# Latent attention between two half-weighted routed-LoRA feed-forward steps, over four batches

A Trainium2 kernel in raw Bass, and a series of changes to it. Each change is traced through the code, then its result is given.

Each engine loops over four batches, and each batch runs a routed-LoRA layer, a latent attention over 16 head pairs and the routed-LoRA layer again, all updating `x_sb`. The attention is a software pipeline of 80 slots, five per pair: in slot u the tensor engine computes scores, the vector engine takes row maxima, the scalar engine exponentiates into the four-deep ring `prob`, and gpsimd scales the rows in place one slot later. Three slots after its scores a slot is transposed through PSUM and copied to the ring `probT`, from which `pv` accumulates a pair into `o_ps` in three groups. The pair is then split into `oT_hi` and `oT_lo`, and `output` multiplies two pairs into `out_ps`, which the vector engine adds to `x_sb`. Every hand-over between engines is a counted semaphore, with 80 counts per batch for slots, 48 for `pv_done` and 32 for `y_ps` and `y_added`.

## The inputs

The reference program's inputs, by name, type and shape:

~~~text
L0_attn_hidden_states: float32 [4, 512, 512]
L0_attn_w_q_down: float32 [512, 192]
L0_attn_w_q_up_nope: float32 [192, 4096]
L0_attn_w_q_up_rope: float32 [192, 2048]
L0_attn_w_kv_down: float32 [512, 64]
L0_attn_w_k_rope: float32 [512, 64]
L0_attn_w_uk: float32 [4096, 64]
L0_attn_w_uv: float32 [4096, 64]
L0_attn_w_out: float32 [4096, 512]
L0_ffn_W_base: float32 [512, 512]
L0_ffn_b_base: float32 [512]
L0_ffn_lora_A: float32 [16, 8, 512]
L0_ffn_lora_B: float32 [16, 512, 8]
L0_ffn_router_W: float32 [16, 512]
L0_ffn_router_b: float32 [16]
L0_ffn_domain_prior: float32 [16]
L0_ffn_active: int32 [4]
~~~

## The kernel

This version passes the check below. Parts that the changes do not touch are left out, as marked.

~~~python
from contextlib import ExitStack
import numpy as np
import concourse.bass as bass
from concourse import mybir
F32 = mybir.dt.float32
F32R = mybir.dt.float32r
BF16 = mybir.dt.bfloat16
I32 = mybir.dt.int32
ALU = mybir.AluOpType
ACT = mybir.ActivationFunctionType
AX = mybir.AxisListType.X
P = 128
NB, S, D = 4, 512, 512
ST = S // P
KC = D // P
H = 32
QL, KVL, DN, DR, DV = 192, 64, 128, 64, 128
HD = KVL + DR
HALF = DR // 2
NE, R = 4, 8
NZ = NE * R
EPS_LN = 1e-5
EPS_PRIOR = 1e-12
LORA_SCALE = 16.0 / 8.0
SCORE_SCALE = float(np.float32(1.0) / np.sqrt(np.float32(DN + DR)))
MASKED = -1e30
PAIRS = H // 2
OH = D // 2
W0 = OH + NZ + NE
WB = W0 + OH
DC = QL + KVL + DR
UNITS = 5
BODY_PAIRS = 4
BODY = UNITS * BODY_PAIRS
BODIES = PAIRS // BODY_PAIRS
MEMBERS = (
    ((0, 3, 0),),
    ((1, 3, 0),),
    ((0, 2, 0), (0, 0, 384)),
    ((1, 2, 0), (1, 0, 384)),
    ((0, 1, 0), (1, 1, 256)),
)
RING = 4
T_LAG = 3
PV_SLOT = {0: 0, 2: 1, 3: 2}
PV_GROUP = (0, 0, 1, 1, 2)
ACT_BANKS = (0, 2, 4)
ACT_COPIES = (1, 1, 2, 2, 3)
DVE_COPIES = (0, 1, 1, 2, 2)
_INS = ["L0_attn_hidden_states", "L0_attn_w_q_down", "L0_attn_w_q_up_nope", "L0_attn_w_q_up_rope",
        "L0_attn_w_kv_down", "L0_attn_w_k_rope", "L0_attn_w_uk", "L0_attn_w_uv", "L0_attn_w_out",
        "L0_ffn_W_base", "L0_ffn_b_base", "L0_ffn_lora_A", "L0_ffn_lora_B", "L0_ffn_router_W",
        "L0_ffn_router_b", "L0_ffn_domain_prior", "L0_ffn_active"]
def rope_tables():
    f = np.float32
    freqs = f(1.0) / f(10000.0) ** (np.arange(0, DR, 2, dtype=f) / f(DR))
# ... lines 57 to 63 left out
def build(nc, hidden, w_q_down, w_q_up_nope, w_q_up_rope, w_kv_down, w_k_rope, w_uk, w_uv, w_out,
          W_base, b_base, lora_A, lora_B, router_W, router_b, domain_prior, active,
          rope_cos, rope_sin, out):
    with ExitStack() as ctx:
        def sem(name):
            return ctx.enter_context(nc.semaphore(name))
# ... lines 70 to 100 left out
        def columns(at, n):
            return small[:, at:at + n]
# ... lines 103 to 154 left out
        Y = [ctx.enter_context(nc.psum_tensor(f"Y{i}", [P, 2, 512], F32)) for i in range(2)]
        X = [ctx.enter_context(nc.psum_tensor(f"X{i}", [P, 512], F32)) for i in range(2)]
        Z = [ctx.enter_context(nc.psum_tensor(f"Z{i}", [P, 512], F32)) for i in range(2)]
        score_ps, probT_ps = X, Z
        o_ps, out_ps, q_ps, qT_ps = Y[0][:, 0, :], Y[0][:, 1, :], Y[1][:, 0, :], Y[1][:, 1, :]
        def f32(t):
            return t.bitcast(F32)
# ... lines 162 to 176 left out
        GATHERED = 5 * NE + 1
        def loop(eng, start, end):
            return nc.Fori(start, end, engines=(eng.engine,), hint_back_edge=True)
        def rounds(eng, n, body):
            body(0)
            with loop(eng, 1, n) as i:
                body(i)
        def first(i):
            return isinstance(i, int) and i == 0
        with nc.Block() as block:
# ... lines 187 to 229 left out
            @block.gpsimd
            def _(pool):
                pool.memset(ident[:], 0.0).then_inc(ident_set, 1)
                pool.memset(causal[:], 0.0).then_inc(ident_set, 1)
                pool.memset(ones, 1.0)
                pool.memset(minus_half, -0.5)
                pool.memset(up_nat[:], 0.0).then_inc(up_zeroed, 1)
                pool.wait_ge(ident_set, 2)
                pool.affine_select(out=ident[:], in_=ident[:], compare_op=ALU.not_equal, fill=1.0, base=0,
                                   pattern=[[-1, P]], channel_multiplier=1).then_inc(ident_set, 1)
                pool.affine_select(out=causal[:], in_=causal[:], compare_op=ALU.is_ge, fill=MASKED, base=0,
                                   pattern=[[-1, P]], channel_multiplier=1).then_inc(masks_set, 1)
                pool.wait_ge(ident_set, 3)
                pool.tensor_copy(ident_bf[:], ident[:]).then_inc(masks_set, 1)
            @block.scalar
            def _(act):
                act.dma_start(cos_sb[:], rope_cos).then_inc(tables_in, 16)
                act.dma_start(sin_sb[:], rope_sin).then_inc(tables_in, 16)
                act.dma_start(down_nat[:, :, 0:QL], w_q_down.rearrange("(c p) n -> p c n", p=P)).then_inc(down_in, 16)
                act.dma_start(down_nat[:, :, QL:QL + KVL],
                              w_kv_down.rearrange("(c p) n -> p c n", p=P)).then_inc(down_in, 16)
                act.dma_start(down_nat[:, :, QL + KVL:DC],
                              w_k_rope.rearrange("(c p) n -> p c n", p=P)).then_inc(down_in, 16)
                act.dma_start(uk_sb[:], w_uk.rearrange("(h d) r -> d h r", d=DN)).then_inc(qside_in, 16)
                act.dma_start(rope_a[:], w_q_up_rope[0:P, :].rearrange("q (h d) -> q h d", d=DR)).then_inc(qside_in, 16)
                for j in range(2):
                    act.dma_start(rope_bb[64 * j:64 * j + 64, :, :],
                                  w_q_up_rope[P:QL, :].rearrange("q (h d) -> q h d", d=DR)).then_inc(qside_in, 16)
                for c in range(KC):
                    act.wait_ge(ffnT_ps, c + 1)
                    nc.scalar.activation(wb_hi[:, c, 0:OH], Y[c % 2][:, 0, 0:OH], ACT.Copy)
                    nc.scalar.activation(wb_hi[:, c, W0:WB], Y[c % 2][:, 0, OH:D], ACT.Copy)
                    nc.scalar.activation(wb_hi[:, c, OH:W0], Y[c % 2][:, 1, 0:NZ + NE], ACT.Copy).then_inc(ffn_hi, 1)
                act.wait_ge(upT_ps, 1)
                nc.scalar.activation(lora_up[:], Z[0][:], ACT.Copy).then_inc(up_hi, 1)
                act.wait_ge(down_in, 48)
                nc.scalar.activation(wd_hi[:], down_nat[:], ACT.Copy).then_inc(down_hi_set, 1)
                act.wait_ge(qside_in, 64)
                nc.scalar.activation(wq1_hi[:, :, KVL:HD], rope_a[:], ACT.Copy)
                nc.scalar.activation(wq2[:, :, KVL:HD], rope_bb[:], ACT.Copy).then_inc(rope_hi_set, 1)
                def query_hi(g):
                    act.wait_ge(nopeT_ps, g + 1)
                    nc.scalar.activation(nopeT_a[:], X[0][:].rearrange("p (h q) -> p h q", h=4),
                                         ACT.Copy).then_inc(nopeTa_set, 1)
                    act.wait_ge(fold_ps, g + 1)
                    nc.scalar.activation(wq1_hi[:, bass.ds(4 * g, 4), 0:KVL],
                                         Z[1][:, 0:256].rearrange("p (h r) -> p h r", h=4), ACT.Copy)
                    nc.scalar.activation(wq2[:, bass.ds(4 * g, 4), 0:KVL],
                                         Z[1][:, 256:512].rearrange("p (h r) -> p h r", h=4),
                                         ACT.Copy).then_inc(fold_hi, 1)
                rounds(act, G4, query_hi)
                act.wait_ge(fold_lo, G4)
                def output_hi(i):
                    for j in range(2):
                        act.wait_ge(outw_ps, 2 * i + j + 1)
                        nc.scalar.activation(wo_hi[:, bass.ds(4 * i + 2 * j, 2), :], Y[j][:],
                                             ACT.Copy).then_inc(outw_hi, 1)
                rounds(act, G4 // 2, output_hi)
                act.wait_ge(prior_eps, 1)
                nc.scalar.activation(prior_row, prior_raw[:], ACT.Ln).then_inc(prior_ln, 1)
# ... lines 290 to 339 left out
                        for h in range(4):
                            c = 64 * (h % 2)
                            last = nc.tensor.matmul(Y[j][c:c + 64, h // 2, :], uv_nat[j][:, h, :],
                                                    wout_nat[j][:, h, :], start=True, stop=True,
                                                    tile_position=(0, c))
                        last.then_inc(outw_ps, 1)
                rounds(pe, G4 // 2, fold_output)
            @block.vector
            def _(dve):
                nc.vector.memset(f32(cq_lo[64:P, 1, :]), 0.0)
                dve.wait_ge(gather_in, 16 * GATHERED)
                dve.wait_ge(up_zeroed, 1)
                for j in range(2):
                    nc.vector.tensor_copy(up_nat[:, :, 64 * j:64 * j + NZ], up_b[:].rearrange("p c e r -> p c (e r)"))
                    last = nc.vector.tensor_copy(up_nat[:, :, 64 * j + NZ:64 * j + NZ + 1], bias_nat[:].unsqueeze(2))
                last.then_inc(up_filled, 1)
                nc.vector.tensor_scalar(prior_raw[:], prior_raw[:], EPS_PRIOR, None, ALU.add).then_inc(prior_eps, 1)
                for c in range(KC):
                    dve.wait_ge(ffn_hi, c + 1)
                    nc.vector.tensor_tensor(wb_lo[:, c, 0:OH], Y[c % 2][:, 0, 0:OH], f32(wb_hi[:, c, 0:OH]), ALU.subtract)
                    nc.vector.tensor_tensor(wb_lo[:, c, W0:WB], Y[c % 2][:, 0, OH:D], f32(wb_hi[:, c, W0:WB]),
                                            ALU.subtract)
                    nc.vector.tensor_tensor(wb_lo[:, c, OH:W0], Y[c % 2][:, 1, 0:NZ + NE], f32(wb_hi[:, c, OH:W0]),
                                            ALU.subtract).then_inc(ffn_lo, 1)
                dve.wait_ge(up_hi, 1)
                nc.vector.tensor_tensor(lora_up[64:P, :], Z[0][64:P, :], f32(lora_up[64:P, :]),
                                        ALU.subtract).then_inc(up_lo, 1)
                dve.wait_ge(down_hi_set, 1)
                nc.vector.tensor_tensor(wd_lo[:], down_nat[:], f32(wd_hi[:]), ALU.subtract)
# ... lines 369 to 371 left out
                def query_lo(g):
# ... lines 373 to 380 left out
                    nc.vector.tensor_tensor(wq2[64:P, heads, 0:KVL],
                                            Z[1][64:P, 256:512].rearrange("p (h r) -> p h r", h=4),
                                            f32(wq2[64:P, heads, 0:KVL]), ALU.subtract).then_inc(fold_lo, 1)
                rounds(dve, G4, query_lo)
                def output_lo(i):
                    for j in range(2):
                        dve.wait_ge(outw_hi, 2 * i + j + 1)
                        pairs = bass.ds(4 * i + 2 * j, 2)
                        nc.vector.tensor_tensor(wo_lo[:, pairs, :], Y[j][:], f32(wo_hi[:, pairs, :]),
                                                ALU.subtract).then_inc(outw_lo, 1)
                rounds(dve, G4 // 2, output_lo)
                dve.wait_ge(prior_ln, 1)
                nc.vector.tensor_tensor(prior_row, prior_row, router_row[:], ALU.add).then_inc(prior_done, 1)
        stats_set, aggr_set, xn_set = sem("stats_set"), sem("aggr_set"), sem("xn_set")
        var_set, rough_set = sem("var_set"), sem("rough_set")
        newton_set, rstd_set = sem("newton_set"), sem("rstd_set")
        xT_ps, xT_hi_set, xT_lo_set = sem("xT_ps"), sem("xT_hi_set"), sem("xT_lo_set")
        ffn_ps, logit_set, max_set, logit_exp_set = sem("ffn_ps"), sem("logit_set"), sem("max_set"), sem("logit_exp_set")
        sum_inv_set, alpha_set, za_set = sem("sum_inv_set"), sem("alpha_set"), sem("za_set")
        zT_ps, zT_hi_set, zT_lo_set = sem("zT_ps"), sem("zT_hi_set"), sem("zT_lo_set")
        y_done, x_updated, z_static = sem("y_done"), sem("x_updated"), sem("z_static")
        x_out = [sem(f"x_out{t}") for t in range(ST)]
        down_ps, down_set, k_cos_set, k_rot_set = sem("down_ps"), sem("down_set"), sem("k_cos_set"), sem("k_rot_set")
        ckT_ps, ckT_hi, ckT_lo = sem("ckT_ps"), sem("ckT_hi"), sem("ckT_lo")
        scores_ps, neg_max_set, prob_set = sem("scores_ps"), sem("neg_max_set"), sem("prob_set")
        inv_sum_set, prob_scaled, probT_done = sem("inv_sum_set"), sem("prob_scaled"), sem("probT_done")
        probT_by_act, probT_by_dve = sem("probT_by_act"), sem("probT_by_dve")
        pv_done = sem("pv_done")
        oT_hi_set, oT_lo_set = sem("oT_hi_set"), sem("oT_lo_set")
        q_done, q_lat_set, q_rot_set, q_tok_set = sem("q_done"), sem("q_lat_set"), sem("q_rot_set"), sem("q_tok_set")
        qT_done, qT_hi_set, qT_lo_set = sem("qT_done"), sem("qT_hi_set"), sem("qT_lo_set")
        y_ps, y_added = sem("y_ps"), sem("y_added")
        def attention(b, slot_work, tail):
            for u in range(BODY):
                slot_work(0, u)
            with loop(b[1], 1, BODIES - 1) as g:
                for u in range(BODY):
                    slot_work(g, u)
            for u in range(BODY + tail):
                slot_work(BODIES - 1, u)
        def known(g, u, least):
            return not isinstance(g, int) or BODY * g + u >= least
        def within(g, u, most):
            return not isinstance(g, int) or BODY * g + u <= most
        def output_reads(b, g, p):
            if p % 2 == 1:
                return 32 * b + 4 * output_index(g, p) + ST
            return 32 * b + 4 * output_index(g, p - 1) + ST
        def output_index(g, p):
            return (BODY_PAIRS // 2) * g + (p - 3) // 2
        def copy_probT(eng, do, b, g, v):
            pair = 16 * b + BODY_PAIRS * g + v // UNITS
            eng.wait_ge(probT_done, 80 * b + BODY * g + v + 1)
            if known(g, v, RING):
                w = v - RING
                eng.wait_ge(pv_done, 3 * (16 * b + BODY_PAIRS * g + w // UNITS) + PV_GROUP[w % UNITS] + 1)
            if eng.engine == nc.scalar.engine:
                do.activation(probT[v % RING][:], probT_ps[v % 2][:], ACT.Copy).then_inc(probT_by_act, 1)
            else:
                do.tensor_copy(probT[v % RING][:], probT_ps[v % 2][:]).then_inc(probT_by_dve, 1)
        SLOTS = UNITS * PAIRS
        LAST_PAIR = PAIRS - 1
        with nc.Block() as block:
            @block.sync
            def _(sp):
                def sequence(b, last):
                    for t in range(ST):
                        sp.wait_ge(x_updated, 8 * b + 4 + t + 1)
                        sp.dma_start(out[bass.ds(b, 1), t * P:(t + 1) * P, :].rearrange("a p d -> (a p) d"),
                                     x_sb[:, t, :]).then_inc(x_out[t], 16)
                    for t in range(ST):
                        sp.wait_ge(x_out[t], 16 * (b + 1))
                        if not last:
                            sp.dma_start(x_sb[:, t, :], hidden[bass.ds(b + 1, 1), t * P:(t + 1) * P, :]
                                         .rearrange("a p d -> (a p) d")).then_inc(x_in[t], 16)
                with loop(sp, 0, NB - 1) as b:
                    sequence(b, False)
                sequence(NB - 1, True)
            @block.gpsimd
            def _(pool):
                def z_constants(after=None):
                    if after is not None:
                        pool.wait_ge(y_added, after)
                    for i in range(2):
                        pad = ident[:, 0:2 * (63 - NZ)].rearrange("p (a z) -> p a z", a=2)
                        nc.gpsimd.tensor_tensor(za[i][:, :, NZ + 1:64], pad, pad, ALU.subtract)
                        nc.gpsimd.tensor_tensor(za[i][:, :, NZ], ones, ones, ALU.mult)
                        last = nc.gpsimd.tensor_tensor(zT_lo[i][:], ident[:], ident[:], ALU.subtract)
                    last.then_inc(z_static, 1)
                def rough_deviations(two):
                    pool.wait_ge(var_set, two + 1)
                    nc.gpsimd.tensor_tensor(rough[:], var_eps[:], minus_half, ALU.pow).then_inc(rough_set, 1)
                z_constants()
                with loop(pool, 0, NB) as b:
                    for two in range(4):
                        rough_deviations(6 * b + two)
                    def halves(n, half):
                        m = 32 * b + 2 * n + half
                        pool.wait_ge(q_rot_set, m + 1)
                        rot = q_tok[:, :, :, KVL:HD].rearrange("p t h (k f) -> p (t h) k f", k=2)
                        nc.gpsimd.tensor_tensor(rot, rot, q_sin[:, :, ::-1, :], ALU.add).then_inc(q_tok_set, 1)
                    halves(0, 0)
                    halves(0, 1)
                    def work(g, u):
                        if known(g, u, 1) and within(g, u, SLOTS):
                            v = u - 1
                            n = 80 * b + BODY * g + v
                            pool.wait_ge(inv_sum_set, n + 1)
                            for m, (_, i, c) in enumerate(MEMBERS[v % UNITS]):
                                w = (i + 1) * P
                                last = nc.gpsimd.tensor_tensor(prob[v % RING][:, c:c + w], prob[v % RING][:, c:c + w],
                                                               inv_sum[:, v % RING, m:m + 1].broadcast_to([P, w]),
                                                               ALU.mult)
                            last.then_inc(prob_scaled, 1)
                        if u % UNITS in (0, 2) and within(g, u, UNITS * LAST_PAIR - 1):
                            halves(BODY_PAIRS * g + u // UNITS + 1, (u % UNITS) // 2)
                    attention((b, pool), work, 1)
                    z_constants(32 * (b + 1))
                    for two in range(4, 6):
                        rough_deviations(6 * b + two)
            @block.tensor
            def _(pe):
                def transpose_x(m, t):
                    pe.wait_ge(xn_set, m + 1)
                    for c in range(KC):
                        last = nc.tensor.transpose(X[t % 2][:, c * P:(c + 1) * P],
                                                   xn[t % 2][:, c * P:(c + 1) * P], ident[:])
                    last.then_inc(xT_ps, 1)
                def ffn(b, which):
                    def main(t):
                        m, f = 12 * b + 8 * which + t, 8 * b + 4 * which + t
                        pe.wait_ge(xT_hi_set, m + 1)
                        pe.wait_ge(xT_lo_set, m + 1)
                        if t >= 2:
                            pe.wait_ge(x_updated, f - 1)
                        for c in range(KC):
                            for j, (xt, w) in enumerate(((xT_hi, wb_hi), (xT_hi, wb_lo), (xT_lo, wb_hi))):
                                for half, (a, z) in enumerate(((0, W0), (W0, WB))):
                                    last = nc.tensor.matmul(Y[t % 2][:, half, 0:z - a], xt[t % 2][:, c, :], w[:, c, a:z],
                                                            start=(c == 0 and j == 0), stop=(c == KC - 1 and j == 2))
                        last.then_inc(ffn_ps, 1)
                    def lora(t):
                        f = 8 * b + 4 * which + t
                        pe.wait_ge(za_set, f + 1)
                        nc.tensor.transpose(Z[t % 2][:, 0:P], za[t % 2][:].rearrange("p a z -> p (a z)"),
                                            ident[:]).then_inc(zT_ps, 1)
                        pe.wait_ge(zT_hi_set, f + 1)
                        pe.wait_ge(zT_lo_set, f + 1)
                        for j, zt in enumerate((zT_hi, zT_lo)):
                            for half in range(2):
                                last = nc.tensor.matmul(Y[t % 2][:, half, 0:OH], zt[t % 2][:],
                                                        lora_up[:, half * OH:(half + 1) * OH],
                                                        start=False, stop=(j == 1), skip_group_check=True)
                        last.then_inc(y_done, 1)
                    transpose_x(12 * b + 8 * which, 0)
                    for t in range(ST):
                        if t + 1 < ST:
                            transpose_x(12 * b + 8 * which + t + 1, t + 1)
                        main(t)
                        if t:
                            lora(t - 1)
                    lora(ST - 1)
# ... lines 543 to 599 left out
                def scores(b, g, u):
                    n = 80 * b + BODY * g + u
                    pair = 16 * b + BODY_PAIRS * g + u // UNITS
                    if u % UNITS == 0:
                        pe.wait_ge(qT_hi_set, 2 * pair + 2)
                        pe.wait_ge(qT_lo_set, 2 * pair + 2)
                    if known(g, u, 2):
                        pe.wait_ge(prob_set, n - 1)
# ... lines 608 to 633 left out
                def pv(b, g, p, group):
# ... lines 635 to 639 left out
                    if group == 0 and known(g, UNITS * p, UNITS):
                        pe.wait_ge(oT_hi_set, pair)
                        pe.wait_ge(oT_lo_set, pair)
                    where = {}
                    for k in banks:
                        for h, i, c in MEMBERS[k]:
                            where[i, h] = (probT[(UNITS * p + k) % RING], c)
                    for i in sorted({i for i, _ in where}, reverse=True):
                        for j in range(i + 1):
                            for h in range(2):
                                src, c = where[i, h]
                                last = nc.tensor.matmul(o_ps[64 * h:64 * h + 64, i * P:(i + 1) * P], ckv[:, j, :],
                                                        src[:, c + j * P:c + (j + 1) * P], start=(j == 0), stop=(j == i),
                                                        tile_position=(0, 64 * h))
                    last.then_inc(pv_done, 1)
                def output(b, g, two, t):
                    n = 32 * b + 4 * two + t
                    if t == 0:
                        pe.wait_ge(oT_hi_set, 16 * b + 2 * two + 2)
                        pe.wait_ge(oT_lo_set, 16 * b + 2 * two + 2)
                    if not (isinstance(two, int) and two == 0 and t == 0):
                        pe.wait_ge(y_added, n)
                    rows = slice(t * P, (t + 1) * P)
                    for k in range(2):
                        w_hi, w_lo = (w[:, bass.ds(2 * two + k, 1), :].rearrange("p a o -> p (a o)")
                                      for w in (wo_hi, wo_lo))
                        for j, (o, w) in enumerate(((oT_hi, w_hi), (oT_hi, w_lo), (oT_lo, w_hi))):
                            last = nc.tensor.matmul(out_ps, o[k][:, rows], w, start=(k == 0 and j == 0),
                                                    stop=(k == 1 and j == 2))
                    last.then_inc(y_ps, 1)
                with loop(pe, 0, NB) as b:
                    ffn(b, 0)
# ... lines 672 to 678 left out
                    def work(g, u):
                        k, p = u % UNITS, u // UNITS
                        if within(g, u, SLOTS - 1):
                            scores(b, g, u)
                        if known(g, u, T_LAG) and within(g, u, SLOTS - 1 + T_LAG):
                            transpose_probs(b, g, u - T_LAG)
                        queries = within(g, u, UNITS * LAST_PAIR - 1)
                        n = BODY_PAIRS * g + p + 1
                        if k in (0, 2) and queries:
                            q_products(b, n, k // 2, False)
                        if k in PV_SLOT and known(g, u, UNITS):
                            pv(b, g, p - 1, PV_SLOT[k])
                        if p % 2 == 1 and k < ST and known(g, u, 3 * UNITS):
                            output(b, g, output_index(g, p), k)
                        if k in (1, 3) and queries:
                            q_transposes(b, n, k // 2, False)
                    attention((b, pe), work, UNITS)
                    for t in range(ST):
                        output(b, BODIES - 1, PAIRS // 2 - 1, t)
                    ffn(b, 1)
            @block.scalar
            def _(act):
                def xT_high(m, t):
                    act.wait_ge(xT_ps, m + 1)
                    nc.scalar.activation(xT_hi[t % 2][:].rearrange("p c q -> p (c q)"), X[t % 2][:],
                                         ACT.Copy).then_inc(xT_hi_set, 1)
                def ffn(b, which):
                    m0, f0 = 12 * b + 8 * which, 8 * b + 4 * which
                    xT_high(m0, 0)
                    xT_high(m0 + 1, 1)
                    for t in range(ST):
                        act.wait_ge(max_set, f0 + t + 1)
                        nc.scalar.activation(logit_exp, logit, ACT.Exp, bias=neg_logit_max, scale=1.0,
                                             accum_out=logit_sum).then_inc(logit_exp_set, 1)
                        if t + 2 < ST:
                            xT_high(m0 + t + 2, t + 2)
                        act.wait_ge(zT_ps, f0 + t + 1)
                        nc.scalar.activation(zT_hi[t % 2][:], Z[t % 2][:, 0:P], ACT.Copy).then_inc(zT_hi_set, 1)
                def down_projection(b):
                    m0 = 12 * b + 4
                    xT_high(m0, 0)
                    xT_high(m0 + 1, 1)
                    for t in range(ST):
# ... lines 722 to 726 left out
                        nc.scalar.activation(flat[:, QL:2 * P + KVL], Y[t % 2][:, 0, P:QL + KVL], ACT.Copy)
                        nc.scalar.activation(ckv[:, t, :], Y[t % 2][:, 0, QL:QL + KVL], ACT.Copy).then_inc(down_set, 1)
                        if t + 2 < ST:
                            xT_high(m0 + t + 2, t + 2)
# ... lines 731 to 734 left out
                        nc.scalar.activation(kT_hi[:, rows], Z[t % 2][:, 2 * P:3 * P], ACT.Copy,
                                             scale=SCORE_SCALE).then_inc(ckT_hi, 1)
                def q_latent(b, n, half):
                    m = 32 * b + 2 * n + half
                    act.wait_ge(q_rot_set, m + 1)
                    if not (isinstance(n, int) and n == 0 and half == 0):
                        act.wait_ge(qT_done, m)
                    nc.scalar.activation(q_tok[:, :, :, 0:KVL].rearrange("p t h r -> p (t h) r"),
                                         q_ps.rearrange("p (a r) -> p a r", r=HD)[:, :, 0:KVL],
                                         ACT.Copy).then_inc(q_lat_set, 1)
                def qT_high(b, n, half, par):
                    act.wait_ge(qT_done, 32 * b + 2 * n + half + 1)
                    nc.scalar.activation(qT_hi[par][:, :, half * 256:(half + 1) * 256],
                                         qT_ps.rearrange("p (h q) -> p h q", h=2), ACT.Copy).then_inc(qT_hi_set, 1)
                with loop(act, 0, NB) as b:
                    ffn(b, 0)
                    down_projection(b)
                    for half in range(2):
                        q_latent(b, 0, half)
                        qT_high(b, 0, half, 0)
                    def work(g, u):
                        k, p = u % UNITS, u // UNITS
                        pair = 16 * b + BODY_PAIRS * g + p
                        if within(g, u, SLOTS - 1):
                            n = 80 * b + BODY * g + u
                            act.wait_ge(neg_max_set, n + 1)
                            if known(g, u, RING):
                                act.wait_ge(probT_done, n - RING + 1)
                            for m, (_, i, c) in enumerate(MEMBERS[k]):
                                w = (i + 1) * P
                                last = nc.scalar.activation(prob[u % RING][:, c:c + w], score_ps[u % 2][:, c:c + w],
                                                            ACT.Exp, bias=neg_max[:, u % RING, m:m + 1], scale=1.0,
                                                            accum_out=row_sum[:, u % RING, m:m + 1])
                            last.then_inc(prob_set, 1)
                        v = u - T_LAG
                        if known(g, u, T_LAG) and within(g, u, SLOTS - 1 + T_LAG) and v % UNITS in ACT_BANKS:
                            copy_probT(act, nc.scalar, b, g, v)
                        if within(g, u, UNITS * LAST_PAIR - 1):
                            n1 = BODY_PAIRS * g + p + 1
                            if k in (1, 3):
                                q_latent(b, n1, k // 2)
                            if k in (2, 4):
                                qT_high(b, n1, k // 2 - 1, (p + 1) % 2)
                        if k == 3 and known(g, u, UNITS):
                            act.wait_ge(pv_done, 3 * pair)
                            if known(g, u, 3 * UNITS):
                                act.wait_ge(y_ps, output_reads(b, g, p))
                            nc.scalar.activation(oT_hi[(p - 1) % 2][:], o_ps, ACT.Copy).then_inc(oT_hi_set, 1)
                    attention((b, act), work, UNITS)
                    ffn(b, 1)
            @block.vector
            def _(dve):
                def deviations(m, two, t, loaded=None):
                    for k in range(2):
                        if loaded is not None:
                            dve.wait_ge(x_in[t + k], loaded)
                        nc.vector.bn_stats(stats[:, k, :], x_sb[:, t + k, :]).then_inc(stats_set, 1)
                    mean_e, dev_e, mean_o, dev_o = stats[:, :, 1], stats[:, :, 2], stats[:, :, 4], stats[:, :, 5]
# ... lines 793 to 802 left out
                    dve.wait_ge(aggr_set, 3 * two + 3)
                    nc.vector.tensor_tensor(var_eps[:], devs[:], gap[:], ALU.add).then_inc(var_set, 1)
                    dve.wait_ge(rough_set, two + 1)
                    nc.vector.tensor_tensor(newton[:], rough[:], rough[:], ALU.mult).then_inc(newton_set, 1)
                    dve.wait_ge(newton_set, 3 * two + 1)
# ... lines 808 to 813 left out
                def norm(m, t):
                    if t >= 2:
                        dve.wait_ge(xT_ps, m - 1)
                    nc.vector.tensor_scalar(xn[t % 2][:], x_sb[:, t, :], mean[:, t % 2:t % 2 + 1], rstd[:, t % 2:t % 2 + 1],
                                            ALU.subtract, ALU.mult).then_inc(xn_set, 1)
                def xT_low(m, t):
                    dve.wait_ge(xT_hi_set, m + 1)
                    nc.vector.tensor_tensor(xT_lo[t % 2][:].rearrange("p c q -> p (c q)"), X[t % 2][:],
                                            f32(xT_hi[t % 2][:]).rearrange("p c q -> p (c q)"),
                                            ALU.subtract).then_inc(xT_lo_set, 1)
                def ffn(b, which):
                    m0, f0 = 12 * b + 8 * which, 8 * b + 4 * which
                    loaded = None if which else 16 * (b + 1)
                    deviations(m0, 6 * b + 4 * which, 0, loaded)
                    norm(m0, 0)
                    norm(m0 + 1, 1)
                    xT_low(m0, 0)
                    xT_low(m0 + 1, 1)
                    dve.wait_ge(z_static, b + 1 + which)
                    for t in range(ST):
                        f = f0 + t
                        dve.wait_ge(ffn_ps, f + 1)
                        nc.vector.tensor_tensor(logit, Y[t % 2][:, 0, OH + NZ:W0], prior_row,
                                                ALU.add).then_inc(logit_set, 1)
                        dve.wait_ge(logit_set, f + 1)
                        nc.vector.reduce_max(neg_logit_max, logit, AX, negate=True).then_inc(max_set, 1)
                        if t == 0:
                            deviations(m0 + 2, 6 * b + 4 * which + 1, 2, loaded)
                        if t + 2 < ST:
                            norm(m0 + t + 2, t + 2)
                        dve.wait_ge(logit_exp_set, f + 1)
                        nc.vector.reciprocal(inv_logit_sum, logit_sum).then_inc(sum_inv_set, 1)
                        dve.wait_ge(sum_inv_set, f + 1)
                        nc.vector.tensor_scalar(alpha, logit_exp, inv_logit_sum, LORA_SCALE,
                                                ALU.mult, ALU.mult).then_inc(alpha_set, 1)
                        dve.wait_ge(alpha_set, f + 1)
                        if t >= 2:
                            dve.wait_ge(zT_ps, f - 1)
                        gate = alpha.unsqueeze(2).broadcast_to([P, NE, R])
                        for half in range(2):
                            last = nc.vector.tensor_tensor(za[t % 2][:, half, 0:NZ].rearrange("p (e r) -> p e r", e=NE),
                                                           Y[t % 2][:, 0, OH:OH + NZ].rearrange("p (e r) -> p e r", e=NE),
                                                           gate, ALU.mult)
                        last.then_inc(za_set, 1)
                        if t + 2 < ST:
                            xT_low(m0 + t + 2, t + 2)
                        dve.wait_ge(zT_hi_set, f + 1)
                        nc.vector.tensor_tensor(zT_lo[t % 2][0:64, :], Z[t % 2][0:64, 0:P], f32(zT_hi[t % 2][0:64, :]),
                                                ALU.subtract).then_inc(zT_lo_set, 1)
                        dve.wait_ge(y_done, f + 1)
                        row = x_sb[:, t, :].rearrange("p (a o) -> p a o", a=2)
                        nc.vector.scalar_tensor_tensor(out=row, in0=Y[t % 2][:, :, 0:OH], scalar=0.5, in1=row,
                                                       op0=ALU.mult, op1=ALU.add).then_inc(x_updated, 1)
                def down_projection(b):
# ... lines 868 to 874 left out
                    for t in range(ST):
# ... lines 876 to 896 left out
                        nc.vector.scalar_tensor_tensor(out=kT_lo[:, rows], in0=Z[t % 2][:, 2 * P:3 * P], scalar=SCORE_SCALE,
                                                       in1=f32(kT_hi[:, rows]), op0=ALU.mult,
                                                       op1=ALU.subtract).then_inc(ckT_lo, 1)
                def q_rotary(b, n, half):
                    m = 32 * b + 2 * n + half
                    dve.wait_ge(q_done, m + 1)
                    if not (isinstance(n, int) and n == 0 and half == 0):
                        dve.wait_ge(qT_done, m)
                    for tt in range(2):
                        t = 2 * half + tt
                        q = q_ps[:, tt * 256:(tt + 1) * 256].rearrange("p (h r) -> p h r", h=2)[:, :, KVL:HD] \
                            .rearrange("p h (k f) -> p h k f", k=2)
                        nc.vector.tensor_tensor(q_tok[:, tt, :, KVL:HD].rearrange("p h (k f) -> p h k f", k=2), q,
                                                cos_sb[:, t, :].unsqueeze(1).unsqueeze(1).broadcast_to([P, 2, 2, HALF]),
                                                ALU.mult)
                        last = nc.vector.tensor_tensor(q_sin[:, 2 * tt:2 * tt + 2, :, :], q,
                                                       sin_sb[:, t, :, :].unsqueeze(1).broadcast_to([P, 2, 2, HALF]),
                                                       ALU.mult)
                    last.then_inc(q_rot_set, 1)
                def qT_low(b, n, half, par):
                    dve.wait_ge(qT_hi_set, 32 * b + 2 * n + half + 1)
                    at = slice(half * 256, (half + 1) * 256)
                    nc.vector.tensor_tensor(qT_lo[par][:, :, at], qT_ps.rearrange("p (h q) -> p h q", h=2),
                                            f32(qT_hi[par][:, :, at]), ALU.subtract).then_inc(qT_lo_set, 1)
                def inverse_sums(b, g, v):
                    n = 80 * b + BODY * g + v
                    dve.wait_ge(prob_set, n + 1)
                    k = len(MEMBERS[v % UNITS])
                    nc.vector.reciprocal(inv_sum[:, v % RING, 0:k], row_sum[:, v % RING, 0:k]).then_inc(inv_sum_set, 1)
                def add_output(b, two, t):
                    dve.wait_ge(y_ps, 32 * b + 4 * two + t + 1)
                    nc.vector.tensor_tensor(x_sb[:, t, :], out_ps, x_sb[:, t, :], ALU.add).then_inc(y_added, 1)
                with loop(dve, 0, NB) as b:
                    ffn(b, 0)
                    down_projection(b)
                    for half in range(2):
                        q_rotary(b, 0, half)
                        qT_low(b, 0, half, 0)
                    def work(g, u):
                        k, p = u % UNITS, u // UNITS
                        pair = 16 * b + BODY_PAIRS * g + p
                        if within(g, u, SLOTS - 1):
                            dve.wait_ge(scores_ps, 80 * b + BODY * g + u + 1)
                            for m, (_, i, c) in enumerate(MEMBERS[k]):
                                last = nc.vector.reduce_max(neg_max[:, u % RING, m:m + 1],
                                                            score_ps[u % 2][:, c:c + (i + 1) * P], AX, negate=True)
                            last.then_inc(neg_max_set, 1)
                        if known(g, u, 1) and within(g, u, SLOTS):
                            inverse_sums(b, g, u - 1)
                        v = u - T_LAG
                        if known(g, u, T_LAG) and within(g, u, SLOTS - 1 + T_LAG) and v % UNITS not in ACT_BANKS:
                            copy_probT(dve, nc.vector, b, g, v)
                        if within(g, u, UNITS * LAST_PAIR - 1):
                            n1 = BODY_PAIRS * g + p + 1
                            if k in (2, 4):
                                qT_low(b, n1, k // 2 - 1, (p + 1) % 2)
                            if k in (0, 2):
                                q_rotary(b, n1, k // 2)
                        if k == 3 and known(g, u, UNITS):
                            dve.wait_ge(oT_hi_set, pair)
                            nc.vector.tensor_tensor(oT_lo[(p - 1) % 2][:], o_ps, f32(oT_hi[(p - 1) % 2][:]),
                                                    ALU.subtract).then_inc(oT_lo_set, 1)
                        if p % 2 == 1 and k < ST and known(g, u, 3 * UNITS):
                            add_output(b, output_index(g, p), k)
                    attention((b, dve), work, UNITS)
                    for t in range(ST):
                        add_output(b, PAIRS // 2 - 1, t)
                    ffn(b, 1)
def kernel(**inputs):
    import numpy as _np
    import concourse.bacc as _bacc
    from concourse import mybir as _mybir
    from concourse.bass_utils import run_bass_kernel_spmd as _run
    nc = _bacc.Bacc("TRN2", target_bir_lowering=False, num_devices=1)
    arrays, args = {}, []
    for name in _INS:
        a = _np.ascontiguousarray(inputs[name])
        arrays[f"in_{name}_dram"] = a
        args.append(nc.dram_tensor(f"in_{name}_dram", a.shape, _mybir.dt.from_np(a.dtype), kind="ExternalInput").ap())
    for name, a in zip(("rope_cos", "rope_sin"), rope_tables()):
        arrays[f"in_{name}_dram"] = a
        args.append(nc.dram_tensor(f"in_{name}_dram", a.shape, F32, kind="ExternalInput").ap())
    args.append(nc.dram_tensor("out_0_dram", (NB, S, D), F32, kind="ExternalOutput").ap())
# ... lines 980 to 983 left out
~~~

## The check

Each version is built for the chip and then run in the instruction-level simulator with its race detector on. The run must end, and the outputs must be finite and agree with the reference within bounds. A version can fail by a data race (a PSUM bank conflict among them), a semaphore race, a deadlock, NaN or inf, wrong values, a read of memory that it has not written, or a refusal by the build. The simulator fills memory that was never written with NaN and refuses most reads of bytes that still belong to an earlier tile.

## Change 1, to the kernel above

~~~diff
--- before.py
+++ after.py
@@ -42,8 +42,10 @@
 )
 RING = 4
 T_LAG = 3
-PV_SLOT = {0: 0, 2: 1, 3: 2}
+PV_SLOT = {1: 0, 3: 1, 4: 2}
 PV_GROUP = (0, 0, 1, 1, 2)
+OUT_SLOT = {0: 0, 1: 1, 2: 2, 4: 3}
+TAIL = UNITS + 1
 ACT_BANKS = (0, 2, 4)
 ACT_COPIES = (1, 1, 2, 2, 3)
 DVE_COPIES = (0, 1, 1, 2, 2)
@@ -688,11 +690,11 @@
                             q_products(b, n, k // 2, False)
                         if k in PV_SLOT and known(g, u, UNITS):
                             pv(b, g, p - 1, PV_SLOT[k])
-                        if p % 2 == 1 and k < ST and known(g, u, 3 * UNITS):
-                            output(b, g, output_index(g, p), k)
+                        if p % 2 == 1 and k in OUT_SLOT and known(g, u, 3 * UNITS) and within(g, u, SLOTS - 1):
+                            output(b, g, output_index(g, p), OUT_SLOT[k])
                         if k in (1, 3) and queries:
                             q_transposes(b, n, k // 2, False)
-                    attention((b, pe), work, UNITS)
+                    attention((b, pe), work, TAIL)
                     for t in range(ST):
                         output(b, BODIES - 1, PAIRS // 2 - 1, t)
                     ffn(b, 1)
@@ -746,6 +748,11 @@
                     act.wait_ge(qT_done, 32 * b + 2 * n + half + 1)
                     nc.scalar.activation(qT_hi[par][:, :, half * 256:(half + 1) * 256],
                                          qT_ps.rearrange("p (h q) -> p h q", h=2), ACT.Copy).then_inc(qT_hi_set, 1)
+                def oT_high(b, g, p):
+                    act.wait_ge(pv_done, 3 * (16 * b + BODY_PAIRS * g + p - 1))
+                    if known(g, UNITS * p, 4 * UNITS):
+                        act.wait_ge(y_ps, 32 * b + ST * ((BODY_PAIRS // 2) * g + (p - 4) // 2) + ST)
+                    nc.scalar.activation(oT_hi[p % 2][:], o_ps, ACT.Copy).then_inc(oT_hi_set, 1)
                 with loop(act, 0, NB) as b:
                     ffn(b, 0)
                     down_projection(b)
~~~

The change moves the tensor engine's `pv` calls and the last `output` call of each four to later slots, lengthens its `attention` tail to `TAIL`, and defines a scalar-engine function `oT_high` that nothing calls. Two things are to be checked: whether every `pv_done` and `y_ps` count awaited in the unchanged scalar and vector slots is reached without a circular wait, and whether the extra tail unit issues no surplus work.

Let Q be the global pair. `PV_SLOT` puts the groups of pair Q-1 in tensor slots 5Q+1, 5Q+3 and 5Q+4, and row block 3 of `output` also moves to 5Q+4. In slot 5Q+3 the scalar engine awaits `3 * pair` and, for odd Q, that block's `y_ps`. It does so after its exponential of 5Q+3, its copy of 5Q and the `q_latent` that tensor slot 5Q+3 transposes. Finishing tensor slot 5Q+4 takes the exponential of 5Q+2 (`n - 1`), gpsimd's scaling and the scalar copy made in slot 5Q+2, and `y_added` for block 2 from vector slot 5Q+2. All of these precede the scalar wait and the vector wait on `oT_hi_set`, so no circle closes. Slot 83 awaits 48 and 28, and both counts are delivered by tensor slot 84. `copy_probT` of v, in slot v+3, awaits the group that read v-4; for v = 5Q to 5Q+4 those groups stand in tensor slots 5Q+1, 5Q+3, 5Q+3, 5Q+4 and 5Q+6, each before the copy's own slot.

`TAIL` is 6, so the tensor engine runs slots 80 to 85. Slot 85 has k = 0, which `PV_SLOT` lacks. Its p = 5 is odd, but `within(g, u, SLOTS - 1)` rejects 85. Scores end at 79, transposes at 82 and queries at 74, so slot 85 issues nothing.

Verdict: it passes the check.

Result: the version passed the check.

## Change 2, to the kernel above

~~~diff
--- before.py
+++ after.py
@@ -494,7 +494,7 @@
                             last.then_inc(prob_scaled, 1)
                         if u % UNITS in (0, 2) and within(g, u, UNITS * LAST_PAIR - 1):
                             halves(BODY_PAIRS * g + u // UNITS + 1, (u % UNITS) // 2)
-                    attention((b, pool), work, 1)
+                    attention((b, pool), work, 0)
                     z_constants(32 * (b + 1))
                     for two in range(4, 6):
                         rough_deviations(6 * b + two)
~~~

The change shortens gpsimd's `attention` tail from one extra slot to none, while its `work` still handles `v = u - 1`. Two things are to be checked: whether every `halves` call still runs, so that `q_tok_set` reaches its awaited counts, and whether `prob_scaled` is still incremented for every slot whose `prob` buffer `transpose_probs` consumes.

`halves` is guarded by `within(g, u, UNITS * LAST_PAIR - 1)`, so its last slot is 72. Two calls before `attention` and thirty inside it give 32 `q_tok_set` increments per batch, none of them in the removed slot. The first place holds.

With tail 0, gpsimd's u ends at 79, and `v = u - 1` ends at 78. `last.then_inc(prob_scaled, 1)` therefore runs 79 times in batch 0. Slot 79 would have been scaled at u = 80. In tensor slot 82 the transposes of slot 79 need the 80th `prob_scaled`, and they stop there. Scalar slot 82 has v = 79, and 79 % 5 = 4 is in `ACT_BANKS`, so `copy_probT` waits for `probT_done` 80. The scalar engine never reaches slot 83, `oT_hi_set` stays at 15, and the vector engine waits for 16 in its slot 83.

Gpsimd has moved on to `z_constants(32 * (b + 1))`, awaiting `y_added` 32. Pairs 3, 5, ..., 15 supplied 7 × 4 = 28. The last four outputs follow the tensor engine's `attention`, behind the blocked transposes. The circle is closed, and batch 0 deadlocks.

Verdict: it deadlocks.

Result: the version deadlocked.

~~~text
DeadlockException: Deadlock detected!
simulate(): machine quiescent with 18 timeline(s) still parked — deadlock:
  core 0 I-1343: parked on SemWait { wait: SyncWait { sync_type: semaphore, id: 192, ant_name: Some("y_added"), wait_mode: sem_ge_reg, wait_value: None, wait_reg: Some("Pool_tmp_1340") }, receive_overhead_ns: 35 }
  core 0 I-1344: parked on DeviceAcquire { device: Engine { engine: Pool, component: WAIT_STAGE }, role: OTHER, parts: DeviceParts { mask: 65535, mode: 0 } }
  core 0 I-1345: parked on DeviceAcquire { device: Engine { engine: Pool, component: WAIT_STAGE }, role: OTHER, parts: DeviceParts { mask: 65535, mode: 0 } }
  core 0 I-1346: parked on DeviceAcquire { device: Engine { engine: Pool, component: WAIT_STAGE }, role: OTHER, parts: DeviceParts { mask: 65535, mode: 0 } }
[cut]
~~~

## Change 3, to the kernel above

~~~diff
--- before.py
+++ after.py
@@ -42,8 +42,10 @@
 )
 RING = 4
 T_LAG = 3
-PV_SLOT = {0: 0, 2: 1, 3: 2}
+PV_SLOT = {1: 0, 3: 1, 4: 2}
 PV_GROUP = (0, 0, 1, 1, 2)
+OUT_SLOT = {0: 0, 1: 1, 2: 2, 4: 3}
+TAIL = UNITS + 1
 ACT_BANKS = (0, 2, 4)
 ACT_COPIES = (1, 1, 2, 2, 3)
 DVE_COPIES = (0, 1, 1, 2, 2)
~~~

The change moves the three `pv` groups to slots 1, 3 and 4 through `PV_SLOT` and defines `OUT_SLOT` and `TAIL`, which nothing uses. Two things are to be checked: whether the scalar engine's slot-3 wait on `pv_done` can be met by a group issued in the tensor engine's slot 4, and whether `copy_probT`'s `pv_done` waits still protect each `probT` buffer without a circular wait.

For global pair Q the groups of pair Q-1 now stand in tensor slots 5Q+1, 5Q+3 and 5Q+4, while scalar slot 5Q+3 awaits `3 * pair`. Ahead of that wait the scalar engine issues its exponential of 5Q+3, its copy of 5Q and `q_latent`, which tensor slot 5Q+3 transposes. The vector engine reaches its wait on `oT_hi_set` after the maximum of 5Q+3 and `inverse_sums` of 5Q+2. Tensor slot 5Q+4 needs the exponential of 5Q+2, gpsimd's scaling of 5Q+1 in slot 5Q+2, and bank 5Q-1 copied in scalar slot 5Q+2; for odd Q, block 3 of `output` in tensor slot 5Q+3 also needs `y_added` from vector slot 5Q+2. All of these come before either wait, so group 2 is issued. For pair 15 it lands in slot 84, the last of the five tail slots, and completes 48.

`copy_probT` of v runs in slot v+3 and awaits the group that read v-4. For v = 5Q to 5Q+4 the copies run in slots 5Q+3 to 5Q+7; their groups are in tensor slots 5Q+1, 5Q+3, 5Q+3, 5Q+4 and 5Q+6. Each group precedes the copy that overwrites its buffer, and each group's own inputs were copied two or more slots earlier.

Verdict: it passes the check.

Result: the version passed the check.
